# A change to a kernel

A Trainium2 kernel in raw Bass. Each change is traced through the code before it is run; then its result is given, and at the end why.

## The inputs

The reference program's inputs, by name, type and shape:

~~~text
x: float32 [4, 32, 32, 768]
L0_conv_Wqkv: float32 [768, 2304]
L0_conv_Wproj: float32 [768, 768]
L0_conv_bproj: float32 [768]
L0_conv_rel_pos_h: float32 [63, 64]
L0_conv_rel_pos_w: float32 [63, 64]
L1_conv_qkv_w: float32 [768, 2304]
L1_conv_qkv_b: float32 [2304]
L1_conv_proj_w: float32 [768, 768]
L1_conv_proj_b: float32 [768]
L1_conv_rel_pos_h: float32 [95, 64]
L1_conv_rel_pos_w: float32 [95, 64]
~~~

## The kernel

This version passes the check below. Parts that the changes do not touch are left out, as marked.

~~~python
from contextlib import ExitStack
import concourse.bass as bass
from concourse import mybir
F32 = mybir.dt.float32
F32R = mybir.dt.float32r
ALU = mybir.AluOpType
ACT = mybir.ActivationFunctionType
AX_X = mybir.AxisListType.X
P = 128
LAYERS, B, HW, C = 2, 4, 32, 768
S = HW * HW
HEADS, HD = 12, 64
PAIRS = HEADS // 2
CT = C // P
TT = S // P
GROUPS = 32
HALF = 512
WC = 256
QKV_CHUNKS, PROJ_CHUNKS = 3 * C // WC, C // WC
CHUNKS = QKV_CHUNKS + PROJ_CHUNKS
OFFS = 2 * HW - 1
SCALE = HD ** -0.5
EPS = 1e-5
STEPS = 8
# ... lines 25 to 31 stand in the diff
    with ExitStack() as ctx:
        def sb(name, shape, dt=F32):
            return ctx.enter_context(nc.sbuf_tensor(name, shape, dt))
        def sem(name):
            return ctx.enter_context(nc.semaphore(name))
        sums_dram = nc.dram_tensor("sums_scratch", (LAYERS * B, HEADS, S), F32, kind="Internal").ap()
        recips_dram = nc.dram_tensor("recips_scratch", (LAYERS * B, HEADS, S), F32, kind="Internal").ap()
        qa = [sb("q_even", [P, CT, S]), sb("q_odd", [P, CT, S])]
        xT = qa[0]
        attn = qa[0]
        k32 = sb("k32", [P, CT, S])
        recip = k32
        v32 = sb("v32", [P, TT, C])
        resid = v32
# ... lines 46 to 48 left out
        xin = qa[1][:, :, :].rearrange("p m s -> p (m s)").rearrange("p (t c) -> p t c", t=TT)
        sumrow = sb("sumrow", [P, S])
        codes = sb("codes", [P, S])
# ... lines 52 to 59 left out
        gstat = sb("gstat", [GROUPS, 4])
        cmean = sb("cmean", [P, CT])
        crstd = sb("crstd", [P, CT])
        dev = sb("dev", [P, CT])
# ... lines 64 to 70 stand in the diff
                  sumrow[:, :].rearrange("p (a n) -> p a n", n=P)]
        def windows(e, kind, first, count):
            base = tab[own[e], kind, first:first + 1]
            return bass.AP(tensor=base.tensor, offset=base.offset, ap=[list(base.ap[0]), [1, count], [1, HW]])
        R = sb("R", [P, 18 * S], F32R)
        def rtile(i):
            return R[:, i * S:(i + 1) * S]
        Qh, Kh, Ql, Q3, K3 = ([rtile(7 * e + i) for e in range(2)] for i in range(5))
        V1, V0 = ([rtile(7 * e + i).rearrange("p (t m) -> p t m", t=TT) for e in range(2)] for i in (5, 6))
        Ph = [rtile(14), rtile(15)]
        Pl = [rtile(16), rtile(17)]
        xh = [rtile(3 + 2 * k) for k in range(CT)]
        xl = [rtile(4 + 2 * k) for k in range(CT)]
        def wsplit(slot, low):
            o = (0 if slot else 15 * S) + low * CT * WC
            return R[:, o:o + CT * WC].rearrange("p (k n) -> p k n", k=CT)
        own = [slice(0, HD), slice(HD, P)]
        other = [slice(HD, P), slice(0, HD)]
        first_other = [HD, 0]
        ps = ctx.enter_context(nc.psum_tensor("ps", [P, 8, HALF], F32))
        def D(i):
            return ps[:, 2 * i:2 * i + 2, :].rearrange("p a n -> p (a n)")
# ... lines 93 to 95 left out
        x_loaded = sem("x_loaded")
        resid_loaded = sem("resid_loaded")
        copied = sem("copied")
        w_loaded = [sem("w_loaded0"), sem("w_loaded1")]
        primed = sem("primed")
        gate = sem("gate")
# ... lines 102 to 110 left out
        xn_ready = sem("xn_ready")
        xh_ready = sem("xh_ready")
        xs_ready = sem("xs_ready")
        wh_ready = sem("wh_ready")
        ws_ready = sem("ws_ready")
# ... lines 116 to 118 left out
        rel_done = sem("rel_done")
        rel_act = sem("rel_act")
# ... lines 121 to 127 stand in the diff
        low_ready = sem("low_ready")
        v1_ready = sem("v1_ready")
        v0_ready = sem("v0_ready")
        max_done = sem("max_done")
        max_taken = sem("max_taken")
        row_done = sem("row_done")
        row_ready = sem("row_ready")
        sc_done = sem("sc_done")
        probs_ready = sem("probs_ready")
        lo_ready = sem("lo_ready")
        pv_done = sem("pv_done")
        out_taken = sem("out_taken")
        sum_taken = sem("sum_taken")
        sum_stored = [sem("sum_stored0"), sem("sum_stored1")]
        rs_loaded = sem("rs_loaded")
        rs_ready = sem("rs_ready")
        rs_stored = sem("rs_stored")
# ... lines 145 to 151 stand in the diff
        stored = sem("stored")
        block = ctx.enter_context(nc.Block())
        def rel_out(op, ps, dst, r, base, on_act):
# ... lines 155 to 165 left out
        def _(sp):
# ... lines 167 to 178 left out
            with sp.Fori(0, LAYERS * B) as lb:
# ... lines 180 to 190 left out
                with sp.Fori(0, PAIRS - 1) as p:
                    for e in range(2):
                        sp.wait_ge(sum_taken, 2 * (2 * (PAIRS * lb + p) + e) + 4)
                        sp.sem_inc(gate, 1)
# ... lines 195 to 227 stand in the diff
            sp.sem_inc(gate, 1)
        @block.tensor
        def _(pe):
            def three(out, a, b, first, last):
# ... lines 232 to 264 stand in the diff
                pe.matmul(ps[0:TT, 4, 0:P], nmax[:, e, :], idt[:, :], start=True, stop=True).then_inc(row_done, 1)
            def scores(e, n, u, s, i, guarded=True):
                if i == 0 and u == 0:
                    pe.wait_ge(low_ready, 2 * (n + 1))
# ... lines 269 to 298 left out
            def pair(g, last_pair):
                for t in range(2 * STEPS):
# ... lines 301 to 304 left out
                    for what in ORDER[u]:
# ... lines 306 to 313 left out
                        elif what == "R":
                            max_row(1 - e, n + 1)
                        else:
# ... lines 317 to 325 stand in the diff
                    last = pe.transpose(D(2 + c % 2)[:, t * P:(t + 1) * P], xin[:, t, c * P:(c + 1) * P], idt[:, :])
                last.then_inc(tr_done, 1)
            def group_sums(n, value):
                if value == 0:
# ... lines 330 to 337 left out
            def group_spread(n, value):
                if value == 0:
                    pe.wait_ge(norm_dve, 7 * n + 1)
                else:
                    pe.wait_ge(norm_pool, n + 1)
                for c in range(CT):
                    last = pe.matmul(ps[:, 5 + 2 * value, c:c + 1], membt[:, c, :], gstat[:, 2 * value:2 * value + 1], start=True, stop=True)
# ... lines 345 to 362 stand in the diff
                    qk_tile(m)
                pe.wait_ge(mt_act, CT * (lb + 1))
# ... lines 365 to 367 left out
                for r in range(HW):
# ... lines 369 to 371 left out
                    for i in range(2):
# ... lines 373 to 378 left out
                        M = table.shape[-1]
                        last = pe.matmul(ps[0:M, r % 8, i * CT * HW:(i + 1) * CT * HW].rearrange("p (m w) -> p m w", m=CT),
                                         table, moving, start=True, stop=True)
                    last.then_inc(rel_done, 1)
                pe.wait_ge(rel_act, HW * (lb + 1))
                pe.wait_ge(rel_dve, HW * (lb + 1))
                for m in range(CT, 2 * CT):
# ... lines 386 to 438 stand in the diff
                return act.activation(out, in_, ACT.Copy)
            def w_high(n, j):
                act.wait_ge(w_loaded[j % 2], 16 * (CHUNKS // 2 * n + j // 2 + 1))
                copy(wsplit(j % 2, 0), wraw[:, j % 2, :, :]).then_inc(wh_ready, 1)
            def x_out(n, c):
                act.wait_ge(tr_done, CT * n + c + 1)
                copy(xT[:, c, :], D(2 + c % 2)).then_inc(xt_ready, 1)
# ... lines 446 to 449 left out
            def split_v(e, pr):
                copy(V1[e][:, :, own[e]], v32[:, :, bass.ds(pr * P + e * HD, HD)]).then_inc(v1_ready, 1)
            def exps(u, s):
                act.wait_ge(sc_done, s + 1)
                act.wait_ge(lo_ready, s + 1)
                act.activation(p32[:, u % 2, :], D(u % 2), ACT.Exp).then_inc(probs_ready, 1)
                act.wait_ge(pv_done, s + 1)
                act.activation(Ph[u % 2], D(u % 2), ACT.Exp).then_inc(probs_ready, 1)
            def out_half(e, pr, s, half):
# ... lines 459 to 467 stand in the diff
                    e, u = t // STEPS, t % STEPS
# ... lines 469 to 475 stand in the diff
                        split_v(1 - e, p + e)
                    if u == ROW_AT and not last_pair:
                        act.wait_ge(sc_done, STEPS * (n + 1))
                        key_high(e, p + 1)
# ... lines 480 to 502 stand in the diff
                for e, at_row, at_col in ((0, 64, 96), (1, 0, 32)):
                    for dst, at, first in ((by_row, at_row, 0), (by_col[0], at_col, 0), (by_col[1], at_col, 24)):
                        kind, count = int(dst is not by_row), dst.shape[1]
                        copy(dst[own[e], :, at:at + HW], windows(e, kind, first, count)).then_inc(tab_ready, 1)
# ... lines 507 to 513 left out
                for r in range(HW):
                    act.wait_ge(rel_done, HW * lb + r + 1)
                    rel_out(act.activation, ps, qa[1], r, 0, True).then_inc(rel_act, 1)
# ... lines 517 to 558 stand in the diff
                dve.tensor_tensor(Pl[u % 2], p32[:, u % 2, :], Ph[u % 2], ALU.subtract).then_inc(lo_ready, 1)
            def query_high(e, pr):
                dve.tensor_copy(Qh[e], qa[e][:, bass.ds(pr, 1), :].rearrange("p a s -> p (a s)")).then_inc(qh_ready, 1)
            def row(e, n):
                dve.wait_ge(row_done, n + 1)
                r = first_other[e]
                dve.tensor_tensor(Q3[e][r:r + TT, :].rearrange("p (t q) -> p t q", t=TT),
                                  ps[0:TT, 4:5, 0:P].to_broadcast([TT, TT, P]),
                                  codes[0:TT, :].rearrange("p (t q) -> p t q", t=TT), ALU.mult).then_inc(row_ready, 1)
            def sum_half(e, g, s, half):
                dve.wait_ge(pv_done, s + 3)
                if half == 0:
# ... lines 571 to 595 stand in the diff
                        dve.wait_ge(sc_done, STEPS * (n + 1))
                        query_high(e, p + 1)
                    ahead = 2 if u > ROW_AT else 1
# ... lines 599 to 621 stand in the diff
                    dve.bn_stats(stats[:, c, 6 * half:6 * half + 6], xT[:, c, half * HALF:(half + 1) * HALF]).then_inc(stat_ready, 1)
            def x_aggregate(n):
                dve.wait_ge(stat_ready, 2 * CT * (n + 1))
                dve.sem_inc(gate, 1)
                for c in range(CT):
                    dve.bn_aggr(mv[:, c, :], stats[:, c, :]).then_inc(aggr_ready, 1)
# ... lines 628 to 642 left out
            def normalise(n):
                dve.wait_ge(norm_pe, 4 * n + 4)
                dve.tensor_copy(crstd[:, :], ps[:, 7, 0:CT]).then_inc(norm_dve, 1)
                dve.wait_ge(norm_dve, 7 * (n + 1))
# ... lines 647 to 654 stand in the diff
            for c in range(CT):
                x_stats(0, c)
            x_aggregate(0)
            means_in(0)
# ... lines 659 to 668 stand in the diff
                    if m == 0:
                        dve.wait_ge(xs_ready, CT * (lb + 1))
# ... lines 671 to 676 left out
                for m in range(CT):
                    dve.wait_ge(mt_done, 2 * CT * lb + CT + m + 1)
                    dve.tensor_scalar(k32[:, m, :], D((CT + m) % 4), qkb[:, CT + m:CT + m + 1], SCALE,
# ... lines 680 to 743 stand in the diff
            pool.memset(gstat[:, 3:4], -0.5).then_inc(primed, 1)
            pool.wait_ge(primed, 1)
            def w_low(lb, j):
                pool.wait_ge(wh_ready, CHUNKS * lb + j + 1)
                pool.tensor_tensor(wsplit(j % 2, 1), wraw[:, j % 2, :, :], wsplit(j % 2, 0), ALU.subtract).then_inc(ws_ready, 1)
            def split_qk(e, pr, n, v_tiles=None):
                pool.wait_ge(qh_ready, n + 1)
                pool.tensor_tensor(Ql[e], qa[e][:, bass.ds(pr, 1), :].rearrange("p a s -> p (a s)"), Qh[e],
# ... lines 752 to 758 stand in the diff
                pool.wait_ge(low_ready, 2 * (n + 1))
                pool.sem_inc(gate, 1)
            def split_v(e, pr, n):
                pool.wait_ge(v1_ready, n + 1)
                pool.tensor_tensor(V0[e][:, :, own[e]], v32[:, :, bass.ds(pr * P + e * HD, HD)], V1[e][:, :, own[e]],
                                   ALU.subtract).then_inc(v0_ready, 1)
            def inverse_deviation(n):
                pool.wait_ge(norm_dve, 7 * n + 6)
# ... lines 767 to 797 stand in the diff
           L1_conv_qkv_w, L1_conv_qkv_b, L1_conv_proj_w, L1_conv_proj_b, L1_conv_rel_pos_h, L1_conv_rel_pos_w):
# ... lines 799 to 830 left out
    out = nc.dram_tensor("state", ((LAYERS + 1) * B, S, C), F32, kind="ExternalOutput").ap()
# ... lines 832 to 834 left out
~~~

## The check

Each version is built for the chip and then run in the instruction-level simulator with its race detector on. The run must end, and the outputs must be finite and agree with the reference within bounds. A version can fail by a data race, a semaphore race, a deadlock, NaN or inf, wrong values, a read of memory that it has not written, or a refusal by the build. The simulator fills memory that was never written with NaN and refuses most reads of bytes that still belong to an earlier tile.

## Change 1, to the kernel above

~~~diff
--- before.py
+++ after.py
@@ -25,7 +25,8 @@
 AHEAD = 2
 ORDER = ["SSV2V", "SSV3V", "SS4VV", "S5SVV", "6SSVV7", "SSVRV", "VVSS0", "SSVV1"]
 TAKES = [[2], [3], [4], [5, 6], [7], [], [0], [1]]
-EARLY = HEADS - 2
+RECIPS = 2 * 16 * (PAIRS - 1) + 16
+V_PLACE = (0, 1, 2, 3, 0, 3)
 ROW_AT = 5
 def two_layers(nc, x, wqkv, wproj, qk_bias, v_bias, proj_bias, rel, code, ident, member, member_t,
                state):
@@ -64,7 +65,7 @@
         dev2 = sb("dev2", [P, CT])
         cvar = sb("cvar", [P, CT])
         nmax = sb("nmax", [P, 2, TT])
-        rs = sb("rs", [P, EARLY * S // P])
+        rs = sb("rs", [P, 2 * S // P])
         k32_flat = k32[:, :, :].rearrange("p m s -> p (m s)")
         by_row = k32_flat[:, 0:HW * 96].rearrange("p (a n) -> p a n", n=96)
         by_col = [k32_flat[:, HW * 96:].rearrange("p (a n) -> p a n", n=P),
@@ -121,7 +122,9 @@
         rel_dve = sem("rel_dve")
         v_done = sem("v_done")
         v_evac = sem("v_evac")
+        code_ready = sem("code_ready")
         fill_dve = sem("fill_dve")
+        fill_done = sem("fill_done")
         qh_ready = sem("qh_ready")
         kh_ready = sem("kh_ready")
         q3_ready = sem("q3_ready")
@@ -145,7 +148,10 @@
         recip_loaded = sem("recip_loaded")
         an_ready = sem("an_ready")
         ah_ready = sem("ah_ready")
-        as_ready = sem("as_ready")
+        al_pool = sem("al_pool")
+        al_dve = sem("al_dve")
+        v_dead = sem("v_dead")
+        y_dead = sem("y_dead")
         xb_ready = sem("xb_ready")
         y_done = sem("y_done")
         y_evac = sem("y_evac")
@@ -195,33 +201,36 @@
                         r = first_other[e]
                         sp.dma_start(sums_dram[bass.ds(lb, 1), bass.ds(2 * p + e, 1), :].rearrange("a h s -> (a h) s"),
                                      sumrow[r:r + 1, :]).then_inc(sum_stored[e], 16)
-                for e in range(2):
-                    sp.wait_ge(sum_stored[e], 16 * (PAIRS - 1) * (lb + 1) + 16)
+                    for e in range(2):
+                        sp.wait_ge(sum_stored[e], 16 * ((PAIRS - e) * lb + p) + 32)
+                        sp.sem_inc(gate, 1)
+                    sp.dma_start(rs[:, :], sums_dram[bass.ds(lb, 1), bass.ds(2 * p, 2)].rearrange("a h s -> (a h s)").rearrange("(p n) -> p n", p=P)).then_inc(rs_loaded, 16)
+                    sp.wait_ge(rs_ready, PAIRS * lb + p + 1)
                     sp.sem_inc(gate, 1)
-                sp.dma_start(rs[:, :], sums_dram[bass.ds(lb, 1), 0:EARLY].rearrange("a h s -> (a h s)").rearrange("(p n) -> p n", p=P)).then_inc(rs_loaded, 16)
-                sp.wait_ge(v0_ready, HEADS * (lb + 1))
+                    sp.dma_start(recips_dram[bass.ds(lb, 1), bass.ds(2 * p, 2)].rearrange("a h s -> (a h s)").rearrange("(p n) -> p n", p=P), rs[:, :]).then_inc(rs_stored, 16)
+                    sp.wait_ge(rs_stored, 16 * (PAIRS * lb + p + 1))
+                    sp.sem_inc(gate, 1)
+                    for e in range(2):
+                        src = recips_dram[bass.ds(lb, 1), bass.ds(2 * p + e, 1), :].rearrange("a h s -> (a h) s").to_broadcast([HD, S])
+                        sp.dma_start(recip[own[e], bass.ds(p, 1), :].rearrange("p a s -> p (a s)"), src).then_inc(recip_loaded, 16)
+                h = HEADS - 2
+                sp.wait_ge(sum_taken, 2 * (HEADS * lb + h) + 4)
                 sp.sem_inc(gate, 1)
-                sp.wait_ge(copied, 16)
+                sp.dma_start(sums_dram[bass.ds(lb, 1), h], sumrow[HD:HD + 1, :]).then_inc(sum_stored[0], 16)
+                sp.wait_ge(sum_stored[0], 16 * PAIRS * (lb + 1) + 16)
                 sp.sem_inc(gate, 1)
-                sp.dma_start(resid[:, :, :], state[bass.ds(lb, 1)].rearrange("a (t p) c -> p (a t) c", p=P)).then_inc(resid_loaded, 16)
-                sp.wait_ge(rs_ready, lb + 1)
+                sp.dma_start(rs[:, 0:S // P], sums_dram[bass.ds(lb, 1), h].rearrange("a s -> (a s)").rearrange("(p n) -> p n", p=P)).then_inc(rs_loaded, 16)
+                sp.wait_ge(rs_ready, PAIRS * (lb + 1))
                 sp.sem_inc(gate, 1)
-                sp.dma_start(recips_dram[bass.ds(lb, 1), 0:EARLY].rearrange("a h s -> (a h s)").rearrange("(p n) -> p n", p=P), rs[:, :]).then_inc(rs_stored, 16)
-                sp.wait_ge(rs_stored, 16 * (lb + 1))
+                sp.dma_start(recips_dram[bass.ds(lb, 1), h].rearrange("a s -> (a s)").rearrange("(p n) -> p n", p=P), rs[:, 0:S // P]).then_inc(rs_stored, 16)
+                sp.wait_ge(rs_stored, 16 * PAIRS * (lb + 1))
                 sp.sem_inc(gate, 1)
-                sp.wait_ge(low_ready, 2 * HEADS * (lb + 1))
-                sp.sem_inc(gate, 1)
-                for e in range(2):
-                    src = recips_dram[bass.ds(lb, 1), 0:EARLY].rearrange("a (p e) s -> a e p s", e=2)[:, e].to_broadcast([HD, PAIRS - 1, S])
-                    sp.dma_start(recip[own[e], 0:PAIRS - 1, :], src).then_inc(recip_loaded, 16)
-                sp.wait_ge(q3_ready, HEADS * (lb + 1))
-                sp.sem_inc(gate, 1)
-                sp.dma_start(xin, state[bass.ds(lb + 1, 1)].rearrange("a (t p) c -> p (a t) c", p=P)).then_inc(x_loaded, 16)
+                sp.dma_start(sumrow[own[0], :], recips_dram[bass.ds(lb, 1), h].to_broadcast([HD, S])).then_inc(recip_loaded, 16)
                 load_chunk(lb, layer, QKV_CHUNKS + 2)
                 following = (lb + 1) % (LAYERS * B) // B
                 load_chunk(lb + 1, following, 0)
                 load_chunk(lb + 1, following, 1)
-                sp.wait_ge(y_evac, CT * (lb + 1) + 1)
+                sp.wait_ge(y_evac, CT * (lb + 1) + 2)
                 sp.sem_inc(gate, 1)
                 sp.dma_start(state[bass.ds(lb + B, 1)].rearrange("a (t p) c -> p (a t) c", p=P), resid[:, :, :]).then_inc(stored, 16)
             sp.wait_ge(stored, 16 * LAYERS * B + 16)
@@ -232,33 +241,37 @@
                 pe.matmul(out, a[0], b[0], start=first, stop=False)
                 pe.matmul(out, a[0], b[1], start=False, stop=False)
                 return pe.matmul(out, a[1], b[0], start=False, stop=last)
-            def transposed_weights_tile(slot, m, dst, first_image_tile=None):
+            def transposed_weights_tile(slot, m, dst, image):
                 cols = slice(m * P, (m + 1) * P)
                 for half in range(2):
                     toks = slice(half * HALF, (half + 1) * HALF)
                     for k in range(CT):
-                        if first_image_tile is not None and half == 0:
-                            pe.wait_ge(xs_ready, CT * first_image_tile + k + 1)
+                        if image is not None and half == 0:
+                            pe.wait_ge(xs_ready, CT * image + k + 1)
                         last = three(dst[:, toks], (wsplit(slot, 0)[:, k, cols], wsplit(slot, 1)[:, k, cols]),
                                      (xh[k][:, toks], xl[k][:, toks]), k == 0, k == CT - 1)
                 return last
-            def token_tile(slot, t, dst):
-                toks = slice(t * P, (t + 1) * P)
-                for k in range(CT):
-                    last = three(dst, (xh[k][:, toks], xl[k][:, toks]),
-                                 (wsplit(slot, 0)[:, k, :], wsplit(slot, 1)[:, k, :]), k == 0, k == CT - 1)
+            def token_group(slot, half, k, dst):
+                for i in range(4):
+                    toks = slice((4 * half + i) * P, (4 * half + i + 1) * P)
+                    last = three(dst[:, i * WC:(i + 1) * WC], (xh[k][:, toks], xl[k][:, toks]),
+                                 (wsplit(slot, 0)[:, k, :], wsplit(slot, 1)[:, k, :]),
+                                 k == 0 and i % 2 == 0, k == CT - 1 and i % 2 == 1)
                 return last
-            def max_tile(e, n, j, guarded=True):
+            def max_tile(e, n, j, first=False):
                 if j == 0:
                     pe.wait_ge(qh_ready, n + 1)
                     pe.wait_ge(kh_ready, n + 1)
-                    if guarded:
+                    if not first:
                         pe.wait_ge(row_ready, n)
-                else:
+                elif not first:
                     pe.wait_ge(max_taken, STEPS * n + j)
+                elif j >= 2:
+                    pe.wait_ge(max_taken, STEPS * n + j - 1)
+                dst = D(1) if first and j % 2 else D(2)
                 for half in range(2):
                     ks = slice(half * HALF, (half + 1) * HALF)
-                    last = pe.matmul(D(2)[:, ks], Qh[e][:, j * P:(j + 1) * P], Kh[e][:, ks], start=True, stop=True)
+                    last = pe.matmul(dst[:, ks], Qh[e][:, j * P:(j + 1) * P], Kh[e][:, ks], start=True, stop=True)
                 last.then_inc(max_done, 1)
             def max_row(e, n):
                 pe.wait_ge(max_taken, STEPS * (n + 1))
@@ -317,9 +330,12 @@
                             max_tile((e + ahead) % 2, n + ahead, int(what))
                         if what in parts:
                             parts[what] += 1
-            def transposes(n, c):
+            def transposes(n, c, after_attention=True):
                 if c == 0:
                     pe.wait_ge(x_loaded, 16 * (n + 1))
+                if c == 1 and after_attention:
+                    pe.wait_ge(out_taken, 2 * HEADS * n + 2)
+                    pe.wait_ge(sum_taken, 2 * HEADS * n + 2)
                 if c >= 2:
                     pe.wait_ge(xt_ready, CT * n + c - 1)
                 for t in range(TT):
@@ -345,18 +361,19 @@
                 last.then_inc(norm_pe, 1)
             pe.wait_ge(consts, 64)
             for c in range(CT):
-                transposes(0, c)
+                transposes(0, c, after_attention=False)
             for value in range(2):
                 group_sums(0, value)
                 group_spread(0, value)
             with pe.Fori(0, LAYERS * B) as lb:
-                pe.wait_ge(y_evac, CT * lb + 1)
                 def qk_tile(m):
                     if m % 2 == 0:
                         pe.wait_ge(ws_ready, CHUNKS * lb + m // 2 + 3)
                     last = transposed_weights_tile(m // 2 % 2, m % 2, D(m % 4), lb if m == 0 else None)
                     last.then_inc(mt_done, 1)
                 for m in range(CT):
+                    if m < 2:
+                        pe.wait_ge(y_evac, CT * lb + m + 1)
                     if m >= 4:
                         pe.wait_ge(mt_act, CT * lb + m - 3)
                         pe.wait_ge(mt_dve, 3 * CT * lb + 2 * (m - 3))
@@ -386,53 +403,64 @@
                     if m >= CT + 4:
                         pe.wait_ge(mt_dve, 3 * CT * lb + 2 * CT + m - CT - 3)
                     qk_tile(m)
+                n0 = HEADS * lb
                 pe.wait_ge(mt_dve, 3 * CT * (lb + 1))
-                for j in range(2 * CT // 2, QKV_CHUNKS):
+                for j in range(CT, QKV_CHUNKS):
                     pe.wait_ge(ws_ready, CHUNKS * lb + j + 3)
-                    for t in range(TT):
-                        d = 2 * (j - CT) + t // 4
-                        if d >= 4 and t % 4 == 0:
-                            pe.wait_ge(v_evac, CT * lb + d - 3)
-                        last = token_tile(j % 2, t, D(d % 4)[:, t % 4 * WC:(t % 4 + 1) * WC])
-                        if t % 4 == 3:
+                    for half in range(2):
+                        d = 2 * (j - CT) + half
+                        if d >= 4:
+                            pe.wait_ge(v_evac, CT * lb + (1 if d == 4 else 4))
+                        for k in range(CT):
+                            last = token_group(j % 2, half, k, D(V_PLACE[d]))
+                            if d == 5:
+                                last.then_inc(v_dead, 1)
+                            if d == 4 and k < 4:
+                                if k == 0:
+                                    pe.wait_ge(v_evac, CT * lb + 3)
+                                max_tile(0, n0, 2 * k, first=True)
+                                max_tile(0, n0, 2 * k + 1, first=True)
+                            if d == 5 and k == 1:
+                                max_row(0, n0)
+                        if d < 5:
                             last.then_inc(v_done, 1)
-                        if j == QKV_CHUNKS - 1:
-                            if t == 0:
-                                pe.wait_ge(v_evac, CT * lb + 3)
-                            max_tile(0, HEADS * lb, t, guarded=False)
-                n0 = HEADS * lb
-                max_row(0, n0)
-                pe.wait_ge(v_evac, CT * (lb + 1))
-                pe.wait_ge(fill_dve, 8 * lb + 2)
                 for u in range(AHEAD):
                     for i in range(2):
                         scores(0, n0, u, None, i, guarded=False)
                 for j in range(2):
                     max_tile(1, n0 + 1, j)
+                pe.wait_ge(v_evac, CT * (lb + 1))
+                pe.sem_inc(gate, 1)
                 with pe.Fori(0, PAIRS - 1) as p:
                     pair(PAIRS * lb + p, False)
                 pair(PAIRS * lb + PAIRS - 1, True)
-                pe.wait_ge(as_ready, CT * (lb + 1))
                 pe.wait_ge(probs_ready, 4 * STEPS * PAIRS * (lb + 1))
-                pe.wait_ge(out_taken, 2 * HEADS * (lb + 1) + 2)
-                pe.wait_ge(sum_taken, 2 * HEADS * (lb + 1) + 2)
                 n = lb + 1
-                between = {(0, 1): lambda: transposes(n, 0), (0, 3): lambda: transposes(n, 1),
-                           (0, 5): lambda: transposes(n, 2), (0, 7): lambda: transposes(n, 3),
-                           (1, 1): lambda: transposes(n, 4), (1, 3): lambda: transposes(n, 5),
-                           (1, 5): lambda: group_sums(n, 0), (1, 7): lambda: group_spread(n, 0),
-                           (2, 1): lambda: group_sums(n, 1), (2, 4): lambda: group_spread(n, 1)}
-                for j in range(PROJ_CHUNKS):
-                    pe.wait_ge(ws_ready, CHUNKS * lb + QKV_CHUNKS + j + 3)
-                    for t in range(TT):
-                        d = 2 * j + t // 4
-                        if d >= 2 and t % 4 == 0:
-                            pe.wait_ge(y_evac, CT * lb + d)
-                        last = token_tile((QKV_CHUNKS + j) % 2, t, D(d % 2)[:, t % 4 * WC:(t % 4 + 1) * WC])
-                        if t % 4 == 3:
+                between = {(0, 1): lambda: transposes(n, 0), (0, 5): lambda: transposes(n, 1),
+                           (1, 1): lambda: transposes(n, 2), (1, 3): lambda: transposes(n, 3),
+                           (1, 5): lambda: transposes(n, 4), (2, 1): lambda: transposes(n, 5),
+                           (2, 4): lambda: group_sums(n, 0), (3, 0): lambda: group_spread(n, 0),
+                           (3, 2): lambda: group_sums(n, 1), (3, 5): lambda: group_spread(n, 1)}
+                for d in range(CT):
+                    j, half = QKV_CHUNKS + d // 2, d % 2
+                    if half == 0:
+                        pe.wait_ge(ws_ready, CHUNKS * lb + j + 3)
+                    if d >= 2:
+                        pe.wait_ge(y_evac, CT * lb + d + 1)
+                    for k in range(CT):
+                        if d == 0 and k == 0:
+                            pe.wait_ge(al_pool, 2 * (lb + 1))
+                        if d == 0 and k >= 2:
+                            pe.wait_ge(al_dve, 5 * lb + k - 1)
+                        if d == 1 and k == CT - 1:
+                            pe.wait_ge(al_dve, 5 * (lb + 1))
+                        last = token_group(j % 2, half, k, D(half))
+                        if d == CT - 1:
+                            last.then_inc(y_dead, 1)
+                        elif k == CT - 1:
                             last.then_inc(y_done, 1)
-                        if (j, t) in between:
-                            between[j, t]()
+                        if (d, k) in between:
+                            between[d, k]()
         @block.scalar
         def _(act):
             def copy(out, in_):
@@ -459,9 +487,11 @@
                 act.wait_ge(pv_done, s + 3)
                 copy(attn[own[e], bass.ds(pr, 1), half * HALF:(half + 1) * HALF].rearrange("p a s -> p (a s)"),
                      ps[own[e], 6 + half, :]).then_inc(out_taken, 1)
-            def attn_high(lb, c):
-                act.wait_ge(an_ready, CT * lb + c + 1)
-                copy(xh[c], attn[:, c, :]).then_inc(ah_ready, 1)
+            def attn_high(c, toks=slice(None)):
+                copy(xh[c][:, toks], attn[:, c, toks]).then_inc(ah_ready, 1)
+            def x_high(n, k):
+                act.wait_ge(xn_ready, CT * n + k + 1)
+                copy(xh[k], xT[:, k, :]).then_inc(xh_ready, 1)
             def pair(lb, p, last_pair):
                 g = PAIRS * lb + p
                 for t in range(2 * STEPS):
@@ -469,7 +499,7 @@
                     n, s = 2 * g + e, 2 * STEPS * g + t
                     if not (last_pair and t + AHEAD >= 2 * STEPS):
                         exps((t + AHEAD) % STEPS, s + AHEAD)
-                    if u % 4 == 3 and not last_pair:
+                    if u % 4 == 3 and not (last_pair and e == 1):
                         out_half(e, p, s, u // 4)
                     if u == 1 and not (last_pair and e == 1):
                         act.wait_ge(pv_done, STEPS * n + 2)
@@ -480,23 +510,33 @@
                     if u == 2 and not (last_pair and e == 1):
                         act.wait_ge(sc_done, STEPS * n)
                         query_copy(1 - e, p + e)
-                    if last_pair and t == 8:
-                        act.wait_ge(sc_done, STEPS * n)
+                    if last_pair and t == 3:
+                        act.wait_ge(q3_ready, HEADS * (lb + 1))
+                        act.wait_ge(low_ready, 2 * HEADS * (lb + 1))
+                        act.wait_ge(copied, 16)
+                        act.dma_start(xin, state[bass.ds(lb + 1, 1)].rearrange("a (t p) c -> p (a t) c", p=P)).then_inc(x_loaded, 16)
+                        act.wait_ge(v0_ready, HEADS * (lb + 1))
+                        act.dma_start(resid[:, :, :], state[bass.ds(lb, 1)].rearrange("a (t p) c -> p (a t) c", p=P)).then_inc(resid_loaded, 16)
+                    if last_pair and t == 7:
+                        act.wait_ge(sc_done, STEPS * (n + 1))
+                        act.wait_ge(an_ready, PAIRS * lb + 4)
+                        attn_high(0)
                         w_high(lb, QKV_CHUNKS)
-                    if last_pair and t in (12, 13):
+                    if last_pair and t == 9:
                         act.wait_ge(pv_done, STEPS * n + 2)
-                        attn_high(lb, t - 12)
+                        attn_high(1)
                     if last_pair and t in (14, 15):
                         act.wait_ge(sc_done, STEPS * (n + 1))
-                        attn_high(lb, t - 12)
+                        if t == 15:
+                            act.wait_ge(an_ready, PAIRS * lb + 5)
+                        attn_high(t - 12)
             for c in range(CT):
                 x_out(0, c)
             w_high(0, 0)
+            for k in range(CT):
+                x_high(0, k)
             with act.Fori(0, LAYERS * B) as lb:
-                act.wait_ge(y_done, CT * lb + 1)
-                for c in range(CT):
-                    act.wait_ge(xn_ready, CT * lb + c + 1)
-                    copy(xh[c], xT[:, c, :]).then_inc(xh_ready, 1)
+                act.wait_ge(y_dead, CT * lb + 1)
                 w_high(lb, 1)
                 act.wait_ge(small, 32 * (lb + 1))
                 act.wait_ge(tab_zero, 2 * (lb + 1))
@@ -517,42 +557,51 @@
                 for m in range(CT + 1, 2 * CT, 2):
                     act.wait_ge(mt_done, 2 * CT * lb + m + 1)
                     w_high(lb, m // 2 + 2)
-                act.wait_ge(v_done, CT * lb + 2)
+                act.wait_ge(v_done, 5 * lb + 2)
                 w_high(lb, QKV_CHUNKS - 1)
-                act.wait_ge(v_done, CT * lb + 4)
+                act.wait_ge(v_done, 5 * lb + 4)
                 copy(Kh[0][other[0], :], codes[HD:P, :])
                 key_high(0, 0)
-                act.wait_ge(v_done, CT * (lb + 1))
+                act.wait_ge(v_dead, CT * lb + 1)
                 query_copy(0, 0)
-                act.wait_ge(v_evac, CT * (lb + 1))
+                act.wait_ge(v_dead, CT * lb + 2)
                 split_v(0, 0)
-                copy(Kh[1][other[1], :], codes[HD:P, :])
+                act.wait_ge(code_ready, lb + 1)
                 key_high(1, 0)
                 exps(0, 2 * STEPS * PAIRS * lb)
                 exps(1, 2 * STEPS * PAIRS * lb + 1)
                 with act.Fori(0, PAIRS - 1) as p:
                     pair(lb, p, False)
                 pair(lb, PAIRS - 1, True)
+                attn_high(4)
                 act.wait_ge(pv_done, 2 * STEPS * PAIRS * (lb + 1) + 2)
-                attn_high(lb, 4)
+                act.wait_ge(an_ready, PAIRS * (lb + 1))
+                act.wait_ge(out_taken, 2 * HEADS * (lb + 1) + 1)
+                attn_high(5, slice(0, HALF))
                 w_high(lb, QKV_CHUNKS + 1)
-                attn_high(lb, 5)
-                for c in range(4):
+                act.wait_ge(out_taken, 2 * HEADS * (lb + 1) + 2)
+                attn_high(5, slice(HALF, S))
+                act.wait_ge(al_pool, 2 * (lb + 1))
+                x_out(lb + 1, 0)
+                act.wait_ge(al_dve, 5 * (lb + 1))
+                for c in range(1, 5):
                     x_out(lb + 1, c)
-                act.wait_ge(y_done, CT * lb + 3)
+                act.wait_ge(y_done, 5 * lb + 2)
                 w_high(lb, QKV_CHUNKS + 2)
-                for c in range(4, CT):
-                    x_out(lb + 1, c)
-                act.wait_ge(y_done, CT * lb + 5)
+                x_out(lb + 1, 5)
+                act.wait_ge(y_done, 5 * lb + 4)
                 w_high(lb + 1, 0)
+                for k in range(CT):
+                    act.wait_ge(y_dead, CT * lb + k + 2)
+                    x_high(lb + 1, k)
         @block.vector
         def _(dve):
             for ring, free in ((ws_ready, 2), (lo_ready, 2), (pv_done, 2), (out_taken, 2), (sum_taken, 2),
-                               (y_done, 1), (y_evac, 1), (stored, 16), (sum_stored[0], 16), (sum_stored[1], 16)):
+                               (y_dead, 1), (y_evac, 2), (stored, 16), (sum_stored[0], 16), (sum_stored[1], 16)):
                 dve.sem_inc(ring, free)
-            def max_take(e, n, j):
+            def max_take(e, n, j, first=False):
                 dve.wait_ge(max_done, STEPS * n + j + 1)
-                dve.tensor_reduce(nmax[:, e, j:j + 1], D(2), AX_X, ALU.max, negate=True).then_inc(max_taken, 1)
+                dve.tensor_reduce(nmax[:, e, j:j + 1], D(1) if first and j % 2 else D(2), AX_X, ALU.max, negate=True).then_inc(max_taken, 1)
             def low(u, s):
                 dve.wait_ge(probs_ready, 2 * (s + 1))
                 dve.wait_ge(pv_done, s + 1)
@@ -571,25 +620,31 @@
                     dve.wait_ge(sum_stored[e], 16 * g + 16)
                 r = first_other[e]
                 dve.tensor_copy(sumrow[r:r + 1, half * HALF:(half + 1) * HALF], ps[r:r + 1, 6 + half, :]).then_inc(sum_taken, 1)
-            def norm_half(e, lb, s, half):
+            def invert_row(lb, a, b, last=False):
+                e = 1
+                half = a // HALF
+                inverse = dve.reciprocal(sumrow[own[e], a:b], ps[other[e], 6 + half, a - half * HALF:b - half * HALF])
+                if last:
+                    inverse.then_inc(sum_taken, 1)
+            def norm_half(lb, half):
+                e = 1
                 cols = slice(half * HALF, (half + 1) * HALF)
-                dve.wait_ge(pv_done, s + 3)
-                for row_of in range(2):
-                    dve.wait_ge(sum_stored[row_of], 16 * (PAIRS - 1) * (lb + 1) + 16)
-                dve.reciprocal(sumrow[own[e], cols], ps[other[e], 6 + half, :]).then_inc(sum_taken, 1)
-                dve.wait_ge(sum_taken, 2 * HEADS * lb + 2 * (HEADS - 2 + e) + half + 3)
+                dve.wait_ge(sum_taken, 2 * HEADS * (lb + 1) + half + 1)
                 dve.tensor_tensor(attn[own[e], PAIRS - 1, cols], ps[own[e], 6 + half, :], sumrow[own[e], cols],
                                   ALU.mult).then_inc(out_taken, 1)
-            def attn_norm(lb, c):
-                dve.tensor_tensor(attn[:, c, :], attn[:, c, :], recip[:, c, :], ALU.mult).then_inc(an_ready, 1)
-            def attn_low(lb, c):
-                dve.wait_ge(ah_ready, CT * lb + c + 1)
-                dve.tensor_tensor(xl[c], attn[:, c, :], xh[c], ALU.subtract).then_inc(as_ready, 1)
-            def pair(lb, p, last_pair):
+            def attn_low(lb, c, count, toks=slice(None)):
+                dve.wait_ge(ah_ready, 7 * lb + count)
+                dve.tensor_tensor(xl[c][:, toks], attn[:, c, toks], xh[c][:, toks], ALU.subtract).then_inc(al_dve, 1)
+            def recips(lb, count, cols):
+                dve.wait_ge(rs_loaded, 16 * (PAIRS * lb + count))
+                dve.reciprocal(rs[:, cols], rs[:, cols]).then_inc(rs_ready, 1)
+            def pair(lb, p, last_pair, first_pair=False):
                 g = PAIRS * lb + p
                 for t in range(2 * STEPS):
                     e, u = t // STEPS, t % STEPS
                     n, s = 2 * g + e, 2 * STEPS * g + t
+                    if u == ROW_AT and e == 0 and first_pair:
+                        dve.wait_ge(fill_done, 4 * lb + 1)
                     if u == ROW_AT and not (last_pair and e == 1):
                         row(1 - e, n + 1)
                     if u == ROW_AT and not last_pair:
@@ -599,23 +654,27 @@
                     if not (last_pair and e + ahead > 1):
                         for j in TAKES[u]:
                             max_take((e + ahead) % 2, n + ahead, j)
-                    if u == 6 and not last_pair:
-                        sum_half(e, (PAIRS - 1) * lb + p, s - 3, 0)
+                    if last_pair and t in (12, 13):
+                        if t == 12:
+                            dve.wait_ge(pv_done, s + 2)
+                            dve.wait_ge(sum_stored[0], 16 * PAIRS * (lb + 1) + 16)
+                        for i in range(2):
+                            a = (2 * (t - 12) + i) * HALF // 4
+                            invert_row(lb, a, a + HALF // 4, last=a + HALF // 4 == HALF)
+                    if u == 6 and not (last_pair and e == 1):
+                        sum_half(e, (PAIRS - e) * lb + p, s - 3, 0)
                     if not (last_pair and t + AHEAD >= 2 * STEPS):
                         low((t + AHEAD) % STEPS, s + AHEAD)
-                    if u == 7 and not last_pair:
-                        sum_half(e, (PAIRS - 1) * lb + p, s, 1)
-                    if last_pair and t == 5:
-                        dve.wait_ge(rs_loaded, 16 * (lb + 1))
-                        dve.reciprocal(rs[:, :], rs[:, :]).then_inc(rs_ready, 1)
-                    if last_pair and t >= 11:
-                        if t == 11:
-                            dve.wait_ge(recip_loaded, 32 * (lb + 1))
-                        attn_norm(lb, t - 11)
-                    if last_pair and t in (14, 15):
-                        attn_low(lb, t - 14)
-                    if last_pair and u % 4 == 3:
-                        norm_half(e, lb, s, u // 4)
+                    if u == 7 and not (last_pair and e == 1):
+                        sum_half(e, (PAIRS - e) * lb + p, s, 1)
+                    if t == 4 and not first_pair:
+                        recips(lb, p, slice(None))
+                    if last_pair and t == 11:
+                        recips(lb, PAIRS, slice(0, S // P))
+                    if last_pair and t == 14:
+                        norm_half(lb, 0)
+                    if last_pair and t == 15:
+                        attn_low(lb, 2, 3)
             def x_stats(n, c):
                 dve.wait_ge(xt_ready, CT * n + c + 1)
                 for half in range(2):
@@ -647,8 +706,14 @@
                 for c in range(CT):
                     dve.tensor_scalar(xT[:, c, :], xT[:, c, :], cmean[:, c:c + 1], crstd[:, c:c + 1],
                                       ALU.subtract, ALU.mult).then_inc(xn_ready, 1)
+            def x_low(n, k):
+                dve.wait_ge(xh_ready, CT * n + k + 1)
+                dve.tensor_tensor(xl[k], xT[:, k, :], xh[k], ALU.subtract).then_inc(xs_ready, 1)
             def y_out(lb, d):
-                dve.wait_ge(y_done, CT * lb + d + 2)
+                if d < CT - 1:
+                    dve.wait_ge(y_done, (CT - 1) * lb + d + 1)
+                else:
+                    dve.wait_ge(y_dead, CT * (lb + 1) + 1)
                 t0, cols = d % 2 * 4, slice(d // 2 * WC, (d // 2 + 1) * WC)
                 out = resid[:, t0:t0 + 4, cols]
                 dve.tensor_tensor(out, D(d % 2).rearrange("p (t n) -> p t n", t=4), out, ALU.add).then_inc(y_evac, 1)
@@ -659,10 +724,9 @@
             deviations(0)
             variances_in(0)
             normalise(0)
+            for k in range(CT):
+                x_low(0, k)
             with dve.Fori(0, LAYERS * B) as lb:
-                for c in range(CT):
-                    dve.wait_ge(xh_ready, CT * lb + c + 1)
-                    dve.tensor_tensor(xl[c], xT[:, c, :], xh[c], ALU.subtract).then_inc(xs_ready, 1)
                 dve.wait_ge(small, 32 * (lb + 1))
                 for m in range(CT):
                     dve.wait_ge(mt_act, CT * lb + m + 1)
@@ -680,64 +744,72 @@
                                       ALU.add, ALU.mult).then_inc(mt_dve, 1)
                 dve.wait_ge(rowb_loaded, 32 * lb + 16)
                 def v_out(d):
-                    dve.wait_ge(v_done, CT * lb + d + 1)
+                    if d < CT - 1:
+                        dve.wait_ge(v_done, (CT - 1) * lb + d + 1)
+                    else:
+                        dve.wait_ge(v_dead, CT * (lb + 1))
                     t0, cols = d % 2 * 4, slice(d // 2 * WC, (d // 2 + 1) * WC)
                     bias = rowb[:, cols].rearrange("p (a n) -> p a n", a=1).to_broadcast([P, 4, WC])
-                    dve.tensor_tensor(v32[:, t0:t0 + 4, cols], D(d % 4).rearrange("p (t n) -> p t n", t=4), bias,
+                    dve.tensor_tensor(v32[:, t0:t0 + 4, cols], D(V_PLACE[d]).rearrange("p (t n) -> p t n", t=4), bias,
                                       ALU.add).then_inc(v_evac, 1)
-                for d in range(4):
+                for d in range(3):
                     v_out(d)
+                dve.wait_ge(v_done, 5 * lb + 4)
                 query_high(0, 0)
-                for half in range(2):
-                    for j in range(4):
-                        max_take(0, HEADS * lb, 4 * half + j)
-                    if half == 0:
-                        v_out(4)
-                dve.wait_ge(v_done, CT * (lb + 1))
+                v_out(3)
+                n0 = HEADS * lb
+                for j in range(TT):
+                    max_take(0, n0, j, first=True)
+                v_out(4)
                 def fill(tile, value):
                     dve.memset(tile.bitcast(F32), value).then_inc(fill_dve, 1)
+                dve.wait_ge(v_dead, CT * lb + 1)
                 fill(Q3[0][other[0], :], 0.0)
+                dve.wait_ge(fill_dve, 4 * lb + 1)
+                row(0, n0)
                 fill(K3[0][other[0], :], 1.0)
-                dve.wait_ge(fill_dve, 8 * lb + 1)
-                row(0, HEADS * lb)
-                v_out(5)
-                query_high(1, 0)
+                dve.wait_ge(v_dead, CT * lb + 2)
                 fill(V1[0][:, :, other[0]], 1.0)
                 fill(V0[0][:, :, other[0]], 0.0)
-                fill(Q3[1][other[1], :], 0.0)
-                fill(K3[1][other[1], :], 1.0)
-                fill(V1[1][:, :, other[1]], 1.0)
-                fill(V0[1][:, :, other[1]], 0.0)
-                for u in range(AHEAD):
-                    low(u, 2 * STEPS * PAIRS * lb + u)
-                for j in range(2):
-                    max_take(1, HEADS * lb + 1, j)
-                with dve.Fori(0, PAIRS - 1) as p:
-                    pair(lb, p, False)
+                dve.wait_ge(v_dead, CT * lb + 3)
+                dve.tensor_copy(Kh[1][other[1], :], codes[HD:P, :]).then_inc(code_ready, 1)
+                query_high(1, 0)
+                v_out(5)
+                max_take(1, n0 + 1, 0)
+                low(0, 2 * STEPS * PAIRS * lb)
+                max_take(1, n0 + 1, 1)
+                low(1, 2 * STEPS * PAIRS * lb + 1)
+                pair(lb, 0, False, first_pair=True)
+                with dve.Fori(0, PAIRS - 2) as i:
+                    pair(lb, i + 1, False)
                 pair(lb, PAIRS - 1, True)
-                for c in range(2, CT):
-                    if c == CT - 1:
-                        dve.wait_ge(out_taken, 2 * HEADS * (lb + 1) + 2)
-                        dve.sem_inc(an_ready, 1)
-                    attn_low(lb, c)
+                attn_low(lb, 3, 4)
+                attn_low(lb, 4, 5)
+                attn_low(lb, 5, 6, slice(0, HALF))
+                dve.wait_ge(pv_done, 2 * STEPS * PAIRS * (lb + 1) + 2)
+                invert_row(lb, HALF, S, last=True)
+                norm_half(lb, 1)
                 n = lb + 1
+                attn_low(lb, 5, 7, slice(HALF, S))
+                x_stats(n, 0)
+                dve.wait_ge(xb_ready, TT // 2 * (2 * lb + 1))
+                y_out(lb, 0)
+                for c in range(1, 4):
+                    x_stats(n, c)
                 dve.wait_ge(xb_ready, TT * (lb + 1))
-                x_stats(n, 0)
-                y_out(lb, 0)
-                x_stats(n, 1)
-                x_stats(n, 2)
                 y_out(lb, 1)
-                x_stats(n, 3)
-                x_stats(n, 4)
+                for c in range(4, CT):
+                    x_stats(n, c)
+                x_aggregate(n)
                 y_out(lb, 2)
-                x_stats(n, 5)
-                x_aggregate(n)
                 means_in(n)
-                y_out(lb, 3)
                 deviations(n)
                 variances_in(n)
+                y_out(lb, 3)
+                normalise(n)
                 y_out(lb, 4)
-                normalise(n)
+                for k in range(CT):
+                    x_low(n, k)
                 y_out(lb, 5)
         @block.gpsimd
         def _(pool):
@@ -752,7 +824,7 @@
                                    ALU.subtract).then_inc(low_ready, 1)
                 pool.wait_ge(kh_ready, n + 1)
                 if v_tiles is not None:
-                    pool.wait_ge(v_done, v_tiles)
+                    pool.wait_ge(v_dead, v_tiles)
                 pool.wait_ge(low_ready, 2 * n + 1)
                 pool.tensor_tensor(K3[e][own[e], :], k32[own[e], bass.ds(pr, 1), :].rearrange("p a s -> p (a s)"),
                                    Kh[e][own[e], :], ALU.subtract).then_inc(low_ready, 1)
@@ -767,31 +839,60 @@
                 pool.tensor_tensor(gstat[:, 2:3], gstat[:, 1:2], gstat[:, 3:4], ALU.pow).then_inc(norm_pool, 1)
                 pool.wait_ge(norm_pool, n + 1)
                 pool.sem_inc(gate, 1)
+            def fill(tile, value):
+                pool.memset(tile.bitcast(F32), value).then_inc(fill_done, 1)
+            def normalise(lb, p):
+                pool.wait_ge(recip_loaded, RECIPS * lb + 32 * (p + 1))
+                pool.wait_ge(out_taken, 2 * HEADS * lb + 4 * (p + 1) + 2)
+                tile = attn[:, bass.ds(p, 1), :].rearrange("p a s -> p (a s)")
+                pool.tensor_tensor(tile, tile, recip[:, bass.ds(p, 1), :].rearrange("p a s -> p (a s)"), ALU.mult).then_inc(an_ready, 1)
+            def attn_low(lb, c):
+                pool.wait_ge(ah_ready, 7 * lb + c + 1)
+                pool.tensor_tensor(xl[c], attn[:, c, :], xh[c], ALU.subtract).then_inc(al_pool, 1)
+            def splits(lb, p, previous):
+                for e in range(2):
+                    n = HEADS * lb + 2 * p + e
+                    split_v(1 - e, p + e, n + 1)
+                    split_qk(e, p + 1, n + 2)
+                    if previous is not None and e == 0:
+                        normalise(lb, previous)
             w_low(0, 0)
             inverse_deviation(0)
             with pool.Fori(0, LAYERS * B) as lb:
-                pool.wait_ge(y_done, CT * lb + 1)
+                pool.wait_ge(y_dead, CT * lb + 1)
                 pool.sem_inc(gate, 1)
                 pool.memset(k32_flat, 0.0).then_inc(tab_zero, 1)
                 pool.memset(sumrow[:, :], 0.0).then_inc(tab_zero, 1)
                 for j in range(1, QKV_CHUNKS):
                     w_low(lb, j)
                 n0 = HEADS * lb
-                split_qk(0, 0, n0, CT * (lb + 1))
+                split_qk(0, 0, n0, CT * lb + 1)
                 split_v(0, 0, n0)
+                pool.wait_ge(v_dead, CT * (lb + 1))
+                pool.sem_inc(gate, 1)
+                fill(Q3[1][other[1], :], 0.0)
+                fill(K3[1][other[1], :], 1.0)
                 split_qk(1, 0, n0 + 1)
-                with pool.Fori(0, PAIRS - 1) as p:
-                    for e in range(2):
-                        n = n0 + 2 * p + e
-                        split_v(1 - e, p + e, n + 1)
-                        split_qk(e, p + 1, n + 2)
+                fill(V1[1][:, :, other[1]], 1.0)
+                fill(V0[1][:, :, other[1]], 0.0)
+                splits(lb, 0, None)
+                with pool.Fori(0, PAIRS - 2) as i:
+                    splits(lb, i + 1, i)
                 split_v(1, PAIRS - 1, n0 + HEADS - 1)
+                normalise(lb, PAIRS - 2)
+                for c in range(2):
+                    attn_low(lb, c)
+                w_low(lb, QKV_CHUNKS)
+                pool.wait_ge(recip_loaded, RECIPS * (lb + 1))
+                pool.wait_ge(out_taken, 2 * HEADS * (lb + 1))
+                tile = attn[own[0], PAIRS - 1, :]
+                pool.tensor_tensor(tile, tile, sumrow[own[0], :], ALU.mult).then_inc(an_ready, 1)
                 pool.wait_ge(resid_loaded, 16 * (lb + 1))
                 pool.wait_ge(rowb_loaded, 32 * (lb + 1))
                 for t in range(TT):
                     pool.tensor_tensor(resid[:, t, :], resid[:, t, :], rowb[:, :], ALU.add).then_inc(xb_ready, 1)
-                for j in range(QKV_CHUNKS, CHUNKS):
-                    w_low(lb, j)
+                w_low(lb, QKV_CHUNKS + 1)
+                w_low(lb, QKV_CHUNKS + 2)
                 inverse_deviation(lb + 1)
                 w_low(lb + 1, 0)
 def kernel(x, L0_conv_Wqkv, L0_conv_Wproj, L0_conv_bproj, L0_conv_rel_pos_h, L0_conv_rel_pos_w,
~~~

### Trace

1. The hunks in order.
 - Constants: `EARLY` goes; `RECIPS` = 176 and `V_PLACE` arrive. `rs` shrinks to 16 columns.
 - Semaphores: `code_ready`, `fill_done`, `al_pool`, `al_dve`, `v_dead`, `y_dead` added; `as_ready` removed.
 - sp: sums and reciprocals travel per pair; head 10 gets its own trip through `sumrow[own[0], :]`; the `xin` and `resid` loads leave.
 - PE: `token_group` accumulates k-outer over two banks; `max_tile` gains `first`; V and projection loops are rebuilt; `between` is retimed.
 - ACT: `attn_high` loses its wait; `xin`/`resid` loads arrive; the tail after the last pair is reordered.
 - DVE: `invert_row`, `norm_half`, `attn_low`, `recips`, `x_low` and a new tail.
 - Pool: fills, `normalise`, two `attn_low`, the last half-tile multiply.

2. sp counters. `sum_stored[0]` starts at 16 and gains 6 stores per trip (five pairs plus head 10); `sum_stored[1]` gains 5. The wait `16 * ((PAIRS - e) * lb + p) + 32` at lb=0, p=0 is 32, one store; at lb=1, p=0 it is 128 for e=0 (16+96+16) and 112 for e=1 (16+80+16). `sum_half` is passed the same `(PAIRS - e) * lb + p`, so its wait means the previous store. `rs_loaded`, `rs_ready`, `rs_stored` each move 6 times per trip. `recip_loaded` moves 5×32+16 = 176 = `RECIPS`. These agree.

3. `sumrow` in the last pair. Does `invert_row` on partitions 64–127 overwrite row 64 (head 10's sums) before its store? At t=12 `dve.wait_ge(sum_stored[0], 16 * PAIRS * (lb + 1) + 16)` covers it. The broadcast into partitions 0–63 follows sp's wait on `sum_stored[1]` for p=4, which covers row 0. `sum_taken` for half 0 reaches 2+22+1 = 25 at lb=0, and `norm_half` waits for 24+1. At t=12 `pv_done >= s + 2` equals t=11's `s + 3`, so bank 6 is complete while PE writes bank 7.

4. `token_group` puts two 256-column groups in each bank. Only `k == 0 and i % 2 == 0` starts; the odd group finds its bits cleared and overwrites, the first idiom of the Trainium skill's PSUM page. Later k add. The numbers hold.

5. The V places: d=0..5 use D(0),D(1),D(2),D(3),D(0),D(3). d=4 waits `v_evac` 1, d=5 waits 4. The first max tiles in D(1)/D(2) wait for 3, and j≥2 waits `max_taken` j-1, so the two alternate. For the first scores into D(0), `v_out(4)` precedes `row` on DVE; the score wait on `row_ready` lies in left-out lines and is not guessed at.

6. Projection interleaving. `y_out(lb, 2)` stands before `means_in(n)` and needs `y_done` from d=2, k=5. Does `group_sums(n, 0)` at (2,4) need `means_in`? Its wait is left out, but `means_in` follows the sums, and the printed wait for `norm_dve` 7n+1 is in `group_spread` at (3,0), after d=2 ends. `variances_in` precedes `y_out(lb, 3)`, so `inverse_deviation` can release (3,5). Pool reaches it after `w_low` of chunk 11, released by `y_done` 5lb+2. No cycle shows in the printed lines.

7. Storage reuse in R at the end of attention. For e=1: Qh=7, Kh=8, Ql=9, Q3=10, K3=11, V1=12, V0=13. For e=0: Q3=3, K3=4, V1=5, V0=6. Ph=14,15; Pl=16,17. `xh[k]` = 3,5,7,9,11,13; `xl[k]` = 4,6,8,10,12,14. Slot 1 weights take tiles 0–2.

8. The reuse waits, one c at a time.
 - c=0: t=7 waits for head 10's scores; tiles 3 and 4 are Q3[0], K3[0], and chunk 9 fills tiles 0–2. Dead.
 - c=1: t=9 waits `pv_done` STEPS*11+2; tiles 5 and 6 are V1[0], V0[0]. Dead.
 - c=2, 3: t=14 waits `sc_done` STEPS*12; tiles 7, 8, 9, 10 are head 11's score operands. Dead.
 - c=4: `xh[4]` is tile 11, K3[1], also dead. `xl[4]` is tile 12, which is V1[1], the value operand of head 11's PV.
 - c=5: `attn_high(5, ...)` follows `act.wait_ge(pv_done, 2 * STEPS * PAIRS * (lb + 1) + 2)`, covering tiles 13 and 14.

9. So what orders DVE's `attn_low(lb, 4, 5)`, which writes all of tile 12, behind the last PV reads? Its only wait is `ah_ready` 7lb+5, the fifth increment: ACT's `attn_high(4)`. That line now stands directly after `pair(lb, PAIRS - 1, True)` and before the full `pv_done` wait; formerly it stood behind that wait.

10. What ACT knows at `attn_high(4)`, lb=0, counting the last pair's steps as 0..15 beyond 80. `exps` for step 15 runs at t=13 and waits `pv_done >= 96`; with the preset 2 that is 94 PV steps, numbers 0..93. PV steps 94 and 95 are open. At t=14, 15 it waits `sc_done` 96, scores only, and `an_ready` 5, which Pool's `normalise(lb, 4)` raises on `out_taken` 22, heads 0..9. `out_half` is skipped for e=1 in the last pair. Nothing covers PV 94 or 95.

11. Does DVE carry a later PV wait of its own? `low` for step 15, at t=13, waits `pv_done` 96, again 94 steps. `invert_row` at t=12 waits s+2 = 94. `norm_half(lb, 0)` at t=14 waits DVE's own `sum_taken`. `attn_low(lb, 2, 3)` and `attn_low(lb, 3, 4)` wait `ah_ready`. The full wait `dve.wait_ge(pv_done, 2 * STEPS * PAIRS * (lb + 1) + 2)` comes after `attn_low(lb, 4, 5)`.

12. Are PV 94 and 95 readers of tile 12? `split_v` writes head 11's values to V1[1]; steps u=6 and 7 finish the second half of its output in bank 7, taken only after the last `pv_done`. The PV matmul lines themselves are left out, but V1 is what Pool's `V0` corrects and what `out_half` results come from. PE starts PV 95 only once exp and `low` of step 95 are ready, while ACT goes on through three copies and DVE through three subtracts. Engines are ordered only by semaphores, so PE may still be reading V1[1] when DVE stores attention low parts there. The write and the reads are unordered. Finding.

13. Remaining places. `transposes(n, 1)` waits `out_taken` and `sum_taken` 24(lb+1)+2 before touching D(3). `xin` aliases qa[1]; the t=3 load waits `q3_ready` and `low_ready` for all heads. `x_out(lb+1, 0)` overwrites attn[:, 0] after `al_pool`; c≥1 after `al_dve` 5, and `al_pool` 2 covers c=1. PE itself waits `al_dve` k-1 and finally 5. For `y_dead`, `x_high(lb+1, k)` waits each k of d=5, the last user of `xh[k]`; `x_low` follows it. These close.

14. Weighing. Counters, PSUM groups and the pair-wise reciprocal trip hold; tile 12 has lost its guard because `attn_high(4)` moved ahead of the `pv_done` wait and DVE's own full `pv_done` wait comes after `attn_low(lb, 4, 5)`. No semaphore path leads from the last two PV steps to `attn_low(lb, 4, 5)`, in the first image already. Wrong values could follow on some schedules, but the race detector would report the SBUF conflict first. The forecast is a data race between DVE's write of `xl[4]` and PE's reads of `V1[1]`.

Verdict before the run: it fails with a data race (chance of passing: 8 in 100).

### Result

The version failed with a data race.

~~~text
RaceCondition: Single-core race (core 0)
READ(R) without proper synchronization with prior op WRITE(R) which is DVE instruction #104, but this READ is only synchronized with DVE instructions through #103.
Prior Instruction I-4108 : DVE Memset out=[dt.float32@R_set+1183744:[[18432, 64], [1, 1024]]] mode=Const constant=1065353216  update:S[fill_dve]++1
Current Instruction I-1590 :  PE Matmult wait:S[row_ready]>=R[PE_tmp_1408] out=[dt.float32@ps_set:[[4096, 128], [1, 512]]] in=[dt.float32r@R_set+3072:[[18432, 128], [1, 512]], dt.float32r@R_set+4096:[[18432, 128], [1, 128]]] start_tensor_calc=True stop_tensor_calc=False tile_size=(128, 128) tile_position=(0, 0) 
~~~

## Trying a fix

The memset is `fill(K3[0][other[0], :], 1.0)`: 1183744 = 64 * 18432 + 4096, so tile 4 from partition 64, DVE #104. The matmul reads tiles 3 and 4, `Q3[0]` and `K3[0]`, after `row_ready`, which reaches only #103, consistent with `row(0, n0)` just ahead of that fill. Both fills formerly preceded `row`; the change puts `K3` after it and deletes `pe.wait_ge(fill_dve, 8 * lb + 2)`. PE must again wait, now for the second of four fills per trip: 4lb+2. A wait on PE keeps the new DVE order. Step 12 of the trace names another unguarded reuse: `attn_low(lb, 4, 5)` writes tile 12, `V1[1]`, before the last two PV steps (likely its readers) are known done. DVE's full `pv_done` wait moves ahead of it.

~~~diff
--- before.py
+++ after.py
@@ -425,4 +425,5 @@
                         if d < 5:
                             last.then_inc(v_done, 1)
+                pe.wait_ge(fill_dve, 4 * lb + 2)
                 for u in range(AHEAD):
                     for i in range(2):
@@ -785,7 +786,7 @@
                 pair(lb, PAIRS - 1, True)
                 attn_low(lb, 3, 4)
+                dve.wait_ge(pv_done, 2 * STEPS * PAIRS * (lb + 1) + 2)
                 attn_low(lb, 4, 5)
                 attn_low(lb, 5, 6, slice(0, HALF))
-                dve.wait_ge(pv_done, 2 * STEPS * PAIRS * (lb + 1) + 2)
                 invert_row(lb, HALF, S, last=True)
                 norm_half(lb, 1)
~~~

The new PE wait counts the `Q3[0]` and `K3[0]` fills of its own trip. Both need only PE work issued earlier, so no cycle arises, and the later two fills follow them on DVE. The moved wait needs PV steps whose `low` and exponentials are already issued, and it now covers tile 12. What remains is another lost guard among the many retimed semaphores, partly resting on left-out lines. Chance of passing: 72 in 100.

The patched version passed the check.

The run confirms that the patched version passes; it was not run on a chip. The `fill_dve` wait cures the reported fault and keeps the fill behind `row`. The moved `pv_done` wait was not tested alone, so it is not proven; its "likely" rests on left-out PV lines. It gives up overlap of `attn_low(lb, 4, 5)` with those PV steps. By the printed lines, setting `attn_high(4)` behind ACT's full `pv_done` wait would also order that write; this was not run.

## Why change 1 failed

A semaphore raised by one DVE instruction says nothing of a later one. The Trainium skill's architecture page says that engines run in parallel and are ordered only by semaphores, so on a chip too PE could read old bytes in place of the ones; not run on a chip. Before the change, fill order and PE's own wait both protected `K3[0]`. Likewise, score completion does not free a PV operand that PV matmuls issued after those scores still read.

The trace in hindsight. The outcome was forecast from another cause than the reported one. Step 14 decided it, and its forecast of the reported race is false: "a data race between DVE's write of `xl[4]` and PE's reads of `V1[1]`". The trace never tested the deleted `fill_dve` wait or the fill moved behind `row`; step 5 left the score wait to left-out lines.

The second fault of steps 8 to 12 recounts correctly: `pv_done` 96 less the preset 2 covers 94 steps, so two stay open before `attn_low(lb, 4, 5)`. It rests on PV lines that are left out. The patched version lacks it, because the full `pv_done` wait now stands before that call. Its failure alone was not run, so the result leaves it open.

To carry over. When a change deletes a wait or moves a write past the instruction whose semaphore a reader waits on, list every writer of the bytes read and check that some remaining wait, direct or through another engine, covers each one.
